# A change to a kernel

A Trainium2 kernel in Tile for eight cores. Each change is traced through the code before it is run; then its result is given, and at the end why.

## The inputs

From the reference program:

~~~python
kernel_name = 'mk_xattn_ffn_d1_seqx_r4_092552'
~~~

The reference program's inputs, by name, type and shape, before any split over the cores:

~~~text
x: bfloat16 [4, 512, 512]
ctx_1024: bfloat16 [4, 512, 256]
L0_xattn_Wq: bfloat16 [128, 256]
L0_xattn_bq: bfloat16 [128]
L0_xattn_Wk: bfloat16 [128, 256]
L0_xattn_bk: bfloat16 [128]
L0_ffn_ln1_w: bfloat16 [512]
L0_ffn_ln2_w: bfloat16 [512]
L0_ffn_wq: bfloat16 [512, 2048]
L0_ffn_wk: bfloat16 [512, 2048]
L0_ffn_wv: bfloat16 [512, 2048]
L0_ffn_wo: bfloat16 [2048, 512]
L0_ffn_gate_w: bfloat16 [16, 512]
L0_ffn_eg_w: bfloat16 [16, 352, 512]
L0_ffn_eu_w: bfloat16 [16, 352, 512]
L0_ffn_ed_w: bfloat16 [16, 512, 352]
L0_ffn_sg_w: bfloat16 [704, 512]
L0_ffn_su_w: bfloat16 [704, 512]
L0_ffn_sd_w: bfloat16 [512, 704]
~~~

## The kernel

This version passes the check below. Lines that stand in the diff are not repeated here, as marked.

~~~python
# ... lines 1 to 3 stand in the diff
    PhysicalAddress,
    get_dma_mask_from_physical,
    logical_to_physical_core_id,
)
F32 = mybir.dt.float32
F16 = mybir.dt.float16
BF16 = mybir.dt.bfloat16
I32 = mybir.dt.int32
AF = mybir.ActivationFunctionType
ALU = mybir.AluOpType
AX = mybir.AxisListType
P = 128
NH = 8
NE = 8
I = 352
I_START = (0, 128, 224)
BATCH = ("core_a", "core_b")
def input_shard_spec():
    return {
        "x": (BATCH, None, None),
        "ctx_1024": (BATCH, None, None),
        "L0_ffn_wq": (None, "hbm"),
        "L0_ffn_wk": (None, "hbm"),
        "L0_ffn_wv": (None, "hbm"),
        "L0_ffn_wo": ("hbm", None),
        "L0_ffn_eg_w": ("hbm", None, None),
        "L0_ffn_eu_w": ("hbm", None, None),
        "L0_ffn_ed_w": ("hbm", None, None),
        "L0_ffn_sg_w": ("hbm", None),
        "L0_ffn_su_w": ("hbm", None),
        "L0_ffn_sd_w": (None, "hbm"),
    }
def phys(logical, node):
    return logical_to_physical_core_id(logical, node, trn_type="TRN2")
def route(arm, rank):
    dst = phys(arm.logical - arm.logical % 8 + rank, arm.node_id_4)
    pa = PhysicalAddress.from_phys(dst)
    return dict(pid=pa.pnc, routing_id=pa.rid, dma_engine_mask=get_dma_mask_from_physical(arm.pa.phys, dst))
def kernel(tc, ins, outs):
    nc = tc.nc
    V, S, G, T, SP = nc.vector, nc.scalar, nc.gpsimd, nc.tensor, nc.sync
    W = {k.replace("L0_ffn_", "").replace("L0_xattn_", "xa_"): v for k, v in ins.items()}
    out = outs[0]
    with (
        tc.tile_pool(name="const", bufs=1) as cp,
        tc.tile_pool(name="weights", bufs=1) as wp,
        tc.tile_pool(name="acts", bufs=1) as ap,
        tc.tile_pool(name="work", bufs=2) as kp,
        tc.psum_pool(name="mm", bufs=6) as mm,
        tc.psum_pool(name="acc", bufs=1) as accp,
# ... lines 54 to 59 stand in the diff
        ctxT = ap.tile([P, 2, 512], BF16, name="ctxT")
        SP.dma_start_transpose(out=ctxT[:], in_=W["ctx_1024"][0])
        x_sb = ap.tile([P, 4, 512], BF16, name="x_sb")
        for c in range(2):
            S.dma_start(out=x_sb[:, 2 * c:2 * c + 2],
                        in_=W["x"][0, c * 256:(c + 1) * 256].rearrange("(t p) d -> p t d", p=P))
        xab = cp.tile([P, 2], BF16, name="xab")
# ... lines 67 to 72 stand in the diff
        for j, nm in enumerate(("wq", "wk", "wv")):
# ... lines 74 to 107 stand in the diff
        for t in (idb, id16):
# ... lines 109 to 116 stand in the diff
        ones = cp.tile([P, P], F16, name="ones")
        tri = cp.tile([P, P], F16, name="tri")
        G.memset(ones[:], 1.0)
        G.affine_select(out=tri[:], in_=ones[:], compare_op=ALU.is_ge, fill=0.0, base=0,
                        pattern=[[1, P]], channel_multiplier=-1)
        iota_i = kp.tile([P, P], I32, name="iota_i", tag="qT", bufs=3)
# ... lines 123 to 221 stand in the diff
        iscale = float(1.0 / np.sqrt(np.float32(128)))
        qTs, probs, aos, aoTs = {}, {}, {}, {}
        def v_proj(t, n):
            ps = bank([P, 512])
            for k in range(4):
                T.matmul(ps[:], lhsT=hT[:, k, t * P:(t + 1) * P],
                         rhs=wqkv[2][:, k, n * 512:(n + 1) * 512], start=k == 0, stop=k == 3)
            (S.copy if n else V.tensor_copy)(v[:, t, n * 512:(n + 1) * 512], ps[:])
        def st_proj(c, hd):
            tok = slice(c * 256, (c + 1) * 256)
            ps = bank([P, 2, 256])
            for j in range(2):
                for k in range(4):
                    T.matmul(ps[:, j], lhsT=wqkv[j][:, k, hd * P:(hd + 1) * P], rhs=hT[:, k, tok],
                             start=k == 0, stop=k == 3)
            qT = kp.tile([P, 256], F16, name="qT", bufs=3)
# ... lines 238 to 243 stand in the diff
                q0, n = (2 * c + i) * P, (2 * c + i + 1) * P
                ps = bank([P, 512])
                T.matmul(ps[:, :n], lhsT=qT[:, i * P:(i + 1) * P], rhs=kT[:, hd, :n], start=True, stop=False)
                T.matmul(ps[:, q0:n], lhsT=idb[:], rhs=mask[:], start=False, stop=True)
                p = kp.tile([P, 512], F16, name="prob", tag=f"prob{i}", bufs=3)
# ... lines 249 to 257 stand in the diff
            for i in range(2):
                for j in range(2 * c + i + 1):
                    T.transpose(ps[:, j, i * P:(i + 1) * P], probs[c, hd, i][:, j * P:(j + 1) * P], id16[:])
            pT = kp.tile([P, 4, 256], F16, name="pT", bufs=2)
            V.tensor_copy(pT[:, 0:nk - 1], ps[:, 0:nk - 1])
            S.copy(pT[:, nk - 1, P:], ps[:, nk - 1, P:])
            probs[c, hd] = pT
        def st_av(c, hd):
            nk = 2 * c + 2
            pT = probs.pop((c, hd))
            if hd == 0:
                aoTs[c] = ap.tile([P, NH, 256], F16, name="aoT")
            if hd % 2 == 0:
                aos[c] = bank([P, 2, 256])
            ao = aos[c]
            for j in range(nk):
                q0 = P if j == nk - 1 else 0
# ... lines 275 to 281 stand in the diff
                for hd in range(NH):
# ... lines 283 to 289 stand in the diff
        prec = ap.tile([P, 2, 512], BF16, name="prec", tag="ctxT")
        own = ap.tile([P, 2, 512], BF16, name="own", tag="qk")
# ... lines 292 to 377 stand in the diff
            t = t[:, :a * b].rearrange("p (a b) -> p a b", a=a)
# ... lines 379 to 398 stand in the diff
            gp, up = bank([P, 3, P]), bank([P, 3, P])
            for wt, dst in ((g, gp), (u, up)):
                for it, i0 in enumerate(I_START):
# ... lines 402 to 408 stand in the diff
        def ex_down(c, e):
            _, _, d, _, do = expert(e)
# ... lines 411 to 437 stand in the diff
                    extra[s]()
        attention(range(0, 12))
        out_proj(0)
        with tc.collective(replica_groups=[list(range(8))], sems=2, shared_outs=[recvb[:]]) as cc:
            def exchange(c):
# ... lines 443 to 463 stand in the diff
                           shared_outs=[prec[:], gath[0][:], gath[1][:]]) as cc:
            def finish(c):
                for i, t in enumerate(range(2 * c, 2 * c + 2)):
                    V.scalar_tensor_tensor(out=fin[:, t], in0=x1[:, t], scalar=0.5, in1=accs[c][i][:],
                                           op0=ALU.mult, op1=ALU.add)
                for arm in tc.SwitchCoreId([mybir.EngineType.Pool], n=512):
                    r = arm.logical % 8
                    t = 2 * c + 1 - r % 2
                    cc.remote_dma(prec[:, c:c + 1], fin[:, t:t + 1], remote_sem=cc.sems[c], **route(arm, r ^ 1))
                cc.wait_inc(cc.sems[c], 16, acquire=[prec[:, c:c + 1]], expected_ns=3000)
                V.tensor_tensor(out=own[:, c], in0=fin[:, bass.ds(2 * c + half, 1)], in1=prec[:, c:c + 1], op=ALU.add)
                for arm in tc.SwitchCoreId([mybir.EngineType.Pool], n=512):
                    r = arm.logical % 8
                    cc.remote_dma(gath[c][:, r:r + 1], own[:, c:c + 1], remote_sem=cc.sems[2 + c], **route(arm, 0))
                    if r == 0:
                        total = sum(
                            bin(get_dma_mask_from_physical(phys(arm.logical + q, arm.node_id_4), arm.pa.phys)).count("1")
                            for q in range(8)
                        )
                        cc.wait_inc(cc.sems[2 + c], total, acquire=[gath[c][:]])
                for hf in range(2):
                    SP.dma_start(
# ... lines 486 to 493 stand in the diff
~~~

## The check

Each version is built for the chip and then run in the instruction-level simulator with its race detector on. The run must end, and the outputs must be finite and agree with the reference within bounds. A version can fail by a data race, a semaphore race, a deadlock, NaN or inf, wrong values, a read of memory that it has not written, or a refusal by the build. The simulator fills memory that was never written with NaN and refuses most reads of bytes that still belong to an earlier tile. Tile gives a tile its slot at its first write; tiles of one tag take their slots in the order in which the code first writes them, while other ready work may be reordered; a deadlock over slots is found when the kernel is built.

## Change 1, to the kernel above

~~~diff
--- before.py
+++ after.py
@@ -1,3 +1,4 @@
+import contextlib
 import numpy as np
 from concourse import bass, mybir
 from concourse.libnrt import (
@@ -54,6 +55,9 @@
     ):
         def bank(shape, dt=F32):
             return mm.tile(shape, dt, name="bank", tag="bank")
+        stack = contextlib.ExitStack()
+        E = mybir.EngineType
+        stack.enter_context(tc.manual_schedule(engines={E.PE, E.Pool, E.DVE, E.Activation, E.SP}))
         xaw = cp.tile([P, 2, 256], BF16, name="xaw", tag="ln2")
         S.dma_start(out=xaw[:, 0], in_=W["xa_Wq"][:, :])
         S.dma_start(out=xaw[:, 1], in_=W["xa_Wk"][:, :])
@@ -67,6 +71,8 @@
         with nc.allow_non_contiguous_dma(reason="bias columns"):
             G.dma_start(out=xab[:, 0:1], in_=W["xa_bq"][:].rearrange("(p o) -> p o", o=1))
             G.dma_start(out=xab[:, 1:2], in_=W["xa_bk"][:].rearrange("(p o) -> p o", o=1))
+        xT = ap.tile([P, 4, 512], BF16, name="xT", tag="xnT")
+        SP.dma_start_transpose(out=xT[:], in_=W["x"][0])
         ln1 = cp.tile([P, 512], BF16, name="ln1")
         SP.dma_start(out=ln1[:], in_=W["ln1_w"][:].partition_broadcast(P))
         wqkv = []
@@ -74,34 +80,41 @@
             t = wp.tile([P, 4, 1024], BF16, name=nm)
             SP.dma_start(out=t[:], in_=W[nm].rearrange("(k p) n -> p k n", p=P))
             wqkv.append(t)
-        wo = wp.tile([P, 8, 512], BF16, name="wo")
-        SP.dma_start(out=wo[:], in_=W["wo"].rearrange("(k p) n -> p k n", p=P))
-        ln2 = cp.tile([P, 512], BF16, name="ln2", tag="ln2")
-        SP.dma_start(out=ln2[:], in_=W["ln2_w"][:].partition_broadcast(P))
         gateT = wp.tile([P, 4, 16], BF16, name="gateT")
         SP.dma_start_transpose(out=gateT[:], in_=W["gate_w"][:, :])
+        ln2 = cp.tile([P, 512], BF16, name="ln2", tag="ln2")
+        wo = wp.tile([P, 8, 512], BF16, name="wo")
         gT, uT, dT = [], [], []
-        for j in range(5):
-            n = 1 if j == 0 else 2
+        for j in range(3):
+            n = 1 if j == 0 else 4
             g = wp.tile([P, 4, n * I], BF16, name=f"gT{j}")
             u = wp.tile([P, 4, n * I], BF16, name=f"uT{j}")
             d = wp.tile([P, 3, n * 512], BF16, name=f"dT{j}")
             if j == 0:
                 src = (W["sg_w"][:, :], W["su_w"][:, :], W["sd_w"][:, :])
             else:
-                es = slice(2 * j - 2, 2 * j)
+                es = slice(4 * j - 4, 4 * j)
                 src = tuple(W[k][es].rearrange("e a b -> (e a) b") for k in ("eg_w", "eu_w", "ed_w"))
+            if j == 2:
+                SP.dma_start(out=ln2[:], in_=W["ln2_w"][:].partition_broadcast(P))
+                SP.dma_start(out=wo[:], in_=W["wo"].rearrange("(k p) n -> p k n", p=P))
+            SP.dma_start_transpose(out=d[:, 2:3], in_=src[2][:, 224:352])
+            SP.dma_start_transpose(out=d[:, 0:2], in_=src[2][:, 0:256])
             SP.dma_start_transpose(out=g[:], in_=src[0])
             SP.dma_start_transpose(out=u[:], in_=src[1])
-            SP.dma_start_transpose(out=d[:, 0:2], in_=src[2][:, 0:256])
-            SP.dma_start_transpose(out=d[:, 2:3], in_=src[2][:, 224:352])
-            G.memset(d[0:32, 2, :], 0.0)
             gT.append(g), uT.append(u), dT.append(d)
+        def clear_overlap(j):
+            G.memset(dT[j][0:32, 2, :], 0.0)
         def expert(e):
             if e is None:
                 return gT[0], uT[0], dT[0], 0, 0
-            j, o = e // 2 + 1, e % 2
+            j, o = e // 4 + 1, e % 4
             return gT[j], uT[j], dT[j], o * I, o * 512
+        dummy = kp.tile([P, 512], BF16, name="dummy", tag="prob1", bufs=3)
+        V.memset(dummy[:], 0.0)
+        warm = bank([P, 512])
+        for n in range(7):
+            T.matmul(warm[:], lhsT=dummy[:, :P], rhs=dummy[:], start=True, stop=True)
         id16 = cp.tile([P, P], F16, name="id16")
         idb = cp.tile([P, P], BF16, name="idb")
         mask = cp.tile([P, P], BF16, name="mask")
@@ -109,8 +122,78 @@
             G.memset(t[:], 0.0)
             G.affine_select(out=t[:], in_=t[:], compare_op=ALU.not_equal, fill=1.0, base=0,
                             pattern=[[-1, P]], channel_multiplier=1)
-        mhalf = cp.tile([P, 4], F32, name="mhalf")
-        G.memset(mhalf[:], -0.5)
+        mhalf = cp.tile([P, 8], F32, name="mhalf")
+        G.memset(mhalf[:, 0:4], -0.5)
+        G.memset(mhalf[:, 4:8], 0.5)
+        xawT = kp.tile([P, 2, 2, P], BF16, name="xawT", tag="prob0", bufs=3)
+        ps = bank([P, 2, 2, P], BF16)
+        for j in range(2):
+            for c in range(2):
+                T.transpose(ps[:, j, c], xaw[:, j, c * P:(c + 1) * P], idb[:])
+        V.tensor_copy(xawT[:, 0], ps[:, 0])
+        S.copy(xawT[:, 1], ps[:, 1])
+        xabf = cp.tile([P, 2], F32, name="xabf")
+        V.tensor_copy(xabf[:], xab[:])
+        stat = ap.tile([P, 4, 2], F32, name="stat")
+        def x_stats(t):
+            bs = kp.tile([P, 6], F32, name="bs")
+            V.bn_stats(out=bs[:], in_=x_sb[:, t])
+            V.bn_aggr(out=stat[:, t], in_=bs[:])
+        x_stats(0)
+        qk = ap.tile([P, 2, 512], F16, name="qk")
+        for j in range(2):
+            ps = bank([P, 512])
+            for c in range(2):
+                T.matmul(ps[:], lhsT=xawT[:, j, c], rhs=ctxT[:, c], start=c == 0, stop=c == 1)
+            if j:
+                V.tensor_scalar(out=qk[:, j], in0=ps[:], scalar1=xabf[:, j:j + 1], scalar2=None, op0=ALU.add)
+            else:
+                S.activation(out=qk[:, j], in_=ps[:], func=AF.Identity, bias=xabf[:, j:j + 1], scale=1.0)
+        att = ap.tile([P, 4, 512], F16, name="att")
+        sts, eps = [], []
+        for m in range(4):
+            ps = bank([P, 512])
+            T.matmul(ps[:], lhsT=qk[:, 0, m * P:(m + 1) * P], rhs=qk[:, 1], start=True, stop=True)
+            st = kp.tile([P, 3], F32, name="xa_st", bufs=4)
+            sts.append(st), eps.append(ps)
+        x_stats(1)
+        for m in range(4):
+            V.tensor_reduce(out=sts[m][:, 0:1], in_=eps[m][:], axis=AX.X, op=ALU.max, negate=True)
+            S.activation(out=att[:, m], in_=eps[m][:], func=AF.Exp, bias=sts[m][:, 0:1], scale=1.0,
+                         accum_out=sts[m][:, 1:2])
+            if m < 2:
+                x_stats(2 + m)
+        base = ap.tile([P, 4], F32, name="base")
+        sig = ap.tile([P, 4], F32, name="sig")
+        rstd = ap.tile([P, 4], F32, name="rstd")
+        V.tensor_scalar(out=base[:], in0=stat[:, :, 1], scalar1=1e-5, scalar2=None, op0=ALU.add)
+        G.tensor_tensor(out=sig[:], in0=base[:], in1=mhalf[:, 4:8], op=ALU.pow)
+        G.tensor_tensor(out=rstd[:], in0=base[:], in1=mhalf[:, 0:4], op=ALU.pow)
+        attT = ap.tile([P, 4, 512], F16, name="attT")
+        tps = [bank([P, 2, 512], F16) for _ in range(2)]
+        for m in range(4):
+            V.reciprocal(sts[m][:, 2:3], sts[m][:, 1:2])
+            V.tensor_scalar(out=att[:, m], in0=att[:, m], scalar1=sts[m][:, 2:3], scalar2=None, op0=ALU.mult)
+            for k in range(4):
+                T.transpose(tps[k // 2][:, k % 2, m * P:(m + 1) * P], att[:, m, k * P:(k + 1) * P], id16[:])
+        diag = kp.tile([P, 4, P], F16, name="diag", tag="prob1", bufs=3)
+        for t in range(4):
+            V.tensor_scalar(out=diag[:, t], in0=id16[:], scalar1=sig[:, t:t + 1], scalar2=None, op0=ALU.mult)
+        for k in range(4):
+            (S.copy if k % 2 else V.tensor_copy)(attT[:, k], tps[k // 2][:, k % 2])
+        x1ps = []
+        for t in range(4):
+            ps = bank([P, 512]) if t < 2 else accp.tile([P, 512], F32, name=f"acc{t % 2}")
+            T.matmul(ps[:], lhsT=diag[:, t], rhs=x_sb[:, t], start=True, stop=False)
+            for k in range(4):
+                T.matmul(ps[:], lhsT=xT[:, k, t * P:(t + 1) * P], rhs=attT[:, k], start=False, stop=k == 3)
+            x1ps.append(ps)
+        shift = ap.tile([P, 4], F32, name="shift")
+        V.scalar_tensor_tensor(out=shift[:], in0=stat[:, :, 0], scalar=-1.0, in1=rstd[:], op0=ALU.mult, op1=ALU.mult)
+        eps11 = ap.tile([P, 4], F32, name="eps11")
+        eps5 = ap.tile([P, 4], F32, name="eps5")
+        V.tensor_scalar(out=eps11[:], in0=base[:], scalar1=1e-11, scalar2=None, op0=ALU.mult)
+        V.tensor_scalar(out=eps5[:], in0=base[:], scalar1=1e-5, scalar2=None, op0=ALU.mult)
         G.memset(mask[:], 0.0)
         G.affine_select(out=mask[:], in_=mask[:], compare_op=ALU.is_ge, fill=-1e9, base=0,
                         pattern=[[-1, P]], channel_multiplier=1)
@@ -123,99 +206,61 @@
         iota = cp.tile([P, P], F16, name="iota")
         G.iota(iota_i[:], pattern=[[1, P]], base=1, channel_multiplier=0)
         G.tensor_copy(iota[:], iota_i[:])
-        xabf = cp.tile([P, 2], F32, name="xabf")
-        V.tensor_copy(xabf[:], xab[:])
-        def pow_mhalf(dst, src, mul, add, n):
-            t = kp.tile([P, 4], F32, name="rs_t")
-            G.tensor_scalar(out=t[:, :n], in0=src, scalar1=mul, scalar2=add, op0=ALU.mult, op1=ALU.add)
-            G.tensor_tensor(out=dst, in0=t[:, :n], in1=mhalf[:, :n], op=ALU.pow)
-            return t
-        xawT = kp.tile([P, 2, 2, P], BF16, name="xawT", tag="prob0", bufs=3)
-        ps = bank([P, 2, 2, P], BF16)
-        for j in range(2):
-            for c in range(2):
-                T.transpose(ps[:, j, c], xaw[:, j, c * P:(c + 1) * P], idb[:])
-        V.tensor_copy(xawT[:], ps[:])
-        stat = ap.tile([P, 4, 2], F32, name="stat")
-        rstd = ap.tile([P, 4], F32, name="rstd")
-        def x_stats(ts):
-            for t in ts:
-                bs = kp.tile([P, 6], F32, name="bs")
-                V.bn_stats(out=bs[:], in_=x_sb[:, t])
-                V.bn_aggr(out=stat[:, t], in_=bs[:])
-        qk = ap.tile([P, 2, 512], F16, name="qk")
-        for j in range(2):
-            ps = bank([P, 512])
-            for c in range(2):
-                T.matmul(ps[:], lhsT=xawT[:, j, c], rhs=ctxT[:, c], start=c == 0, stop=c == 1)
-            if j:
-                V.tensor_scalar(out=qk[:, j], in0=ps[:], scalar1=xabf[:, j:j + 1], scalar2=None, op0=ALU.add)
-            else:
-                S.activation(out=qk[:, j], in_=ps[:], func=AF.Identity, bias=xabf[:, j:j + 1], scale=1.0)
-        x_stats(range(4))
-        pow_mhalf(rstd[:], stat[:, :, 1], 1.0, 1e-5, 4)
-        att = ap.tile([P, 4, 512], F16, name="att")
-        xn = ap.tile([P, 4, 512], F16, name="xn")
-        for m in range(4):
-            ps = bank([P, 512])
-            T.matmul(ps[:], lhsT=qk[:, 0, m * P:(m + 1) * P], rhs=qk[:, 1], start=True, stop=True)
-            st = kp.tile([P, 3], F32, name="xa_st", bufs=4)
-            V.tensor_reduce(out=st[:, 0:1], in_=ps[:], axis=AX.X, op=ALU.max, negate=True)
-            S.activation(out=att[:, m], in_=ps[:], func=AF.Exp, bias=st[:, 0:1], scale=1.0, accum_out=st[:, 1:2])
-            V.reciprocal(st[:, 2:3], st[:, 1:2])
-            V.tensor_scalar(out=att[:, m], in0=att[:, m], scalar1=st[:, 2:3], scalar2=None, op0=ALU.mult)
-        for t in range(4):
-            G.tensor_scalar(out=xn[:, t], in0=x_sb[:, t], scalar1=stat[:, t, 0:1],
-                            scalar2=rstd[:, t:t + 1], op0=ALU.subtract, op1=ALU.mult) if t % 2 else \
-                V.tensor_scalar(out=xn[:, t], in0=x_sb[:, t], scalar1=stat[:, t, 0:1],
-                                scalar2=rstd[:, t:t + 1], op0=ALU.subtract, op1=ALU.mult)
-        xnT = ap.tile([P, 4, 512], F16, name="xnT")
-        attT = ap.tile([P, 4, 512], F16, name="attT")
-        for dst, src, ev in ((xnT, xn, (S.copy, S.copy)), (attT, att, (V.tensor_copy, S.copy))):
-            for half in range(2):
-                ps = bank([P, 2, 512], F16)
-                for kk in range(2):
-                    k = 2 * half + kk
-                    for t in range(4):
-                        T.transpose(ps[:, kk, t * P:(t + 1) * P], src[:, t, k * P:(k + 1) * P], id16[:])
-                ev[half](dst[:, 2 * half:2 * half + 2], ps[:])
         x1 = ap.tile([P, 4, 512], F16, name="x1")
         y = ap.tile([P, 4, 512], F16, name="y")
         hT = ap.tile([P, 4, 512], F16, name="hT", tag="att")
         stat2 = ap.tile([P, 4, 2], F32, name="stat2")
         f1 = ap.tile([P, 4], F32, name="f1")
-        x1ps = []
-        for t in range(4):
-            ps = bank([P, 512]) if t < 2 else accp.tile([P, 512], F32, name=f"acc{t % 2}")
-            T.matmul(ps[:], lhsT=idb[:], rhs=x_sb[:, t], start=True, stop=False)
-            for k in range(4):
-                T.matmul(ps[:], lhsT=xnT[:, k, t * P:(t + 1) * P], rhs=attT[:, k], start=False, stop=k == 3)
-            x1ps.append(ps)
-        def norm1(c):
+        t2 = ap.tile([P, 4], F32, name="t2")
+        h1s = {}
+        def norm1_stat(t):
+            bs = kp.tile([P, 6], F32, name="bs")
+            V.bn_stats(out=bs[:], in_=x1ps[t][:])
+            V.bn_aggr(out=stat2[:, t], in_=bs[:])
+        def norm1_f(c):
+            cs = slice(2 * c, 2 * c + 2)
+            V.scalar_tensor_tensor(out=t2[:, cs], in0=stat2[:, cs, 1], scalar=1.0 + 1e-6, in1=eps11[:, cs],
+                                   op0=ALU.mult, op1=ALU.add)
+            G.tensor_tensor(out=f1[:, cs], in0=t2[:, cs], in1=mhalf[:, 0:2], op=ALU.pow)
+        def norm1_h(c):
+            h = h1s[c] = kp.tile([P, 2, 512], F16, name="h", tag="h2", bufs=2)
+            nb = kp.tile([P, 1], F32, name="nb")
+            t = 2 * c + 1
+            V.scalar_tensor_tensor(out=nb[:], in0=stat2[:, t, 0:1], scalar=-1.0, in1=f1[:, t:t + 1],
+                                   op0=ALU.mult, op1=ALU.mult)
+            S.activation(out=y[:, t], in_=x1ps[t][:], func=AF.Identity, bias=nb[:], scale=f1[:, t:t + 1])
+            V.tensor_scalar(out=y[:, t - 1], in0=x1ps[t - 1][:], scalar1=stat2[:, t - 1, 0:1],
+                            scalar2=f1[:, t - 1:t], op0=ALU.subtract, op1=ALU.mult)
+            for i in range(2):
+                V.tensor_tensor(out=h[:, i], in0=y[:, 2 * c + i], in1=ln1[:], op=ALU.mult)
+        def norm1_trans(c):
+            ps = bank([P, 4, 256], F16)
+            for i in range(2):
+                for k in range(4):
+                    T.transpose(ps[:, k, i * P:(i + 1) * P], h1s[c][:, i, k * P:(k + 1) * P], id16[:])
+            cols = slice(c * 256, (c + 1) * 256)
+            V.tensor_copy(hT[:, 0:2, cols], ps[:, 0:2])
+            S.copy(hT[:, 2:4, cols], ps[:, 2:4])
+        def norm1_res(c):
             cs = slice(2 * c, 2 * c + 2)
             for t in range(2 * c, 2 * c + 2):
-                bs = kp.tile([P, 6], F32, name="bs")
-                V.bn_stats(out=bs[:], in_=x1ps[t][:])
-                V.bn_aggr(out=stat2[:, t], in_=bs[:])
-            var = stat2[:, cs, 1]
-            t2 = pow_mhalf(f1[:, cs], var, 1.0 + 1e-6, 1e-11, 2)
-            h = kp.tile([P, 2, 512], F16, name="h", tag="h2", bufs=2)
-            hps = bank([P, 4, 256], F16)
-            for i, t in enumerate(range(2 * c, 2 * c + 2)):
-                V.tensor_scalar(out=y[:, t], in0=x1ps[t][:], scalar1=stat2[:, t, 0:1],
-                                scalar2=f1[:, t:t + 1], op0=ALU.subtract, op1=ALU.mult)
-                S.copy(x1[:, t], x1ps[t][:])
-                V.tensor_tensor(out=h[:, i], in0=y[:, t], in1=ln1[:], op=ALU.mult)
-                for k in range(4):
-                    T.transpose(hps[:, k, i * P:(i + 1) * P], h[:, i, k * P:(k + 1) * P], id16[:])
-            S.copy(hT[:, :, c * 256:(c + 1) * 256], hps[:])
+                S.activation(out=x1[:, t], in_=x1ps[t][:], func=AF.Identity, bias=shift[:, t:t + 1],
+                             scale=rstd[:, t:t + 1])
             rs = kp.tile([P, 2], F32, name="rs")
-            pow_mhalf(rs[:], var, 1.0, 1e-5, 2)
-            G.tensor_tensor(out=rs[:], in0=rs[:], in1=t2[:, :2], op=ALU.mult)
+            G.tensor_tensor(out=rs[:], in0=stat2[:, cs, 1], in1=eps5[:, cs], op=ALU.add)
+            G.tensor_tensor(out=rs[:], in0=rs[:], in1=mhalf[:, 0:2], op=ALU.pow)
+            G.tensor_tensor(out=rs[:], in0=rs[:], in1=t2[:, cs], op=ALU.mult)
             G.tensor_tensor(out=rs[:], in0=rs[:], in1=f1[:, cs], op=ALU.mult)
             for i, t in enumerate(range(2 * c, 2 * c + 2)):
                 G.tensor_scalar(out=y[:, t], in0=y[:, t], scalar1=rs[:, i:i + 1], scalar2=None, op0=ALU.mult)
-        norm1(0)
+        norm1_stat(0)
+        norm1_stat(1)
+        norm1_f(0)
+        norm1_stat(2)
+        norm1_h(0)
+        norm1_trans(0)
+        norm1_stat(3)
+        norm1_f(1)
         kT = ap.tile([P, NH, 512], F16, name="kT")
         v = ap.tile([P, 4, 1024], F16, name="v")
         sendb = ap.tile([P, 4, 512], F16, name="sendb", tag="xnT")
@@ -238,6 +283,7 @@
             S.mul(qT[:], ps[:, 0], iscale)
             S.copy(kT[:, hd, tok], ps[:, 1])
             qTs[c, hd] = qT
+        sums = {}
         def st_score(c, hd):
             qT = qTs.pop((c, hd))
             for i in range(2):
@@ -249,9 +295,14 @@
                 st = kp.tile([P, 3], F32, name="at_st", bufs=6)
                 V.tensor_reduce(out=st[:, 0:1], in_=ps[:, :n], axis=AX.X, op=ALU.max, negate=True)
                 S.activation(out=p[:, :n], in_=ps[:, :n], func=AF.Exp, bias=st[:, 0:1], scale=1.0, accum_out=st[:, 1:2])
+                probs[c, hd, i] = p
+                sums[c, hd, i] = st
+        def st_norm(c, hd):
+            for i in range(2):
+                n = (2 * c + i + 1) * P
+                p, st = probs[c, hd, i], sums.pop((c, hd, i))
                 V.reciprocal(st[:, 2:3], st[:, 1:2])
                 V.tensor_scalar(out=p[:, :n], in0=p[:, :n], scalar1=st[:, 2:3], scalar2=None, op0=ALU.mult)
-                probs[c, hd, i] = p
         def st_trans(c, hd):
             nk = 2 * c + 2
             ps = bank([P, 4, 256], F16)
@@ -275,7 +326,7 @@
                 T.matmul(ao[:, hd % 2, q0:], lhsT=v[:, j, hd * P:(hd + 1) * P], rhs=pT[:, j, q0:],
                          start=j == 0, stop=j == nk - 1)
             if hd % 2:
-                V.tensor_copy(aoTs[c][:, hd - 1:hd + 1], ao[:])
+                S.copy(aoTs[c][:, hd - 1:hd + 1], ao[:])
         def out_proj(c):
             for i in range(2):
                 ps = bank([P, 512])
@@ -283,7 +334,7 @@
                     T.matmul(ps[:], lhsT=aoTs[c][:, hd, i * P:(i + 1) * P], rhs=wo[:, hd], start=hd == 0, stop=hd == NH - 1)
                 (S.copy if i else V.tensor_copy)(sendb[:, 2 * c + i], ps[:])
         half = V.snap(V.partition_id() % 2)
-        recvb = ap.tile([P, 4, 512], F16, name="recvb", tag="xn")
+        recvb = ap.tile([P, 4, 512], F16, name="recvb")
         G.memset(recvb[:], 0.0)
         h2T = ap.tile([P, 2, 4, 256], F16, name="h2T", tag="x_sb")
         fin = ap.tile([P, 4, 512], BF16, name="fin", tag="att")
@@ -292,86 +343,101 @@
         G.memset(prec[:], 0.0)
         selWT = [kp.tile([P, NE, 256], F16, name="selWT0", bufs=1),
                  ap.tile([P, NE, 256], F16, name="selWT1", tag="attT")]
-        moe = kp.tile([P, 2688], BF16, name="moe", bufs=1)
+        moe = kp.tile([P, 3456], BF16, name="moe", bufs=1)
         xg = [wp.tile([P, 4, 2, 512], F16, name="xg0", tag="wq"),
               None]
         h2s, cwls, posms = {}, {}, {}
-        def norm2(c):
+        sy, x2s, r2s = {}, {}, {}
+        def norm2_pre(c):
+            for t in range(2 * c, 2 * c + 2):
+                sy[t] = kp.tile([P, 512], F32, name=f"x2_{t % 2}", bufs=1)
+                G.tensor_tensor(out=sy[t][:], in0=sendb[:, t], in1=y[:, t], op=ALU.add)
+        def norm2_sum(c):
             ms = kp.tile([P, 2], F32, name="ms")
-            x2s = []
-            h2 = kp.tile([P, 2, 512], F16, name="h2", bufs=2)
+            h2s[c] = kp.tile([P, 2, 512], F16, name="h2", bufs=2)
             for i, t in enumerate(range(2 * c, 2 * c + 2)):
-                x2 = kp.tile([P, 512], F32, name=f"x2_{i}", bufs=1)
-                x2s.append(x2)
-                G.tensor_tensor(out=x2[:], in0=sendb[:, t], in1=recvb[:, t], op=ALU.add)
-                G.tensor_tensor(out=x2[:], in0=x2[:], in1=y[:, t], op=ALU.add)
-                S.activation(out=h2[:, i], in_=x2[:], func=AF.Square, accum_out=ms[:, i:i + 1])
-            r = kp.tile([P, 2], F32, name="r_x2")
-            pow_mhalf(r[:], ms[:], 1.0 / 512, 1e-6, 2)
+                V.tensor_tensor(out=sy[t][:], in0=sy[t][:], in1=recvb[:, t], op=ALU.add)
+                S.activation(out=h2s[c][:, i], in_=sy[t][:], func=AF.Square, accum_out=ms[:, i:i + 1])
+            r = r2s[c] = kp.tile([P, 2], F32, name="r_x2")
+            rt = kp.tile([P, 2], F32, name="r_t")
+            G.tensor_scalar(out=rt[:], in0=ms[:], scalar1=1.0 / 512, scalar2=1e-6, op0=ALU.mult, op1=ALU.add)
+            G.tensor_tensor(out=r[:], in0=rt[:], in1=mhalf[:, 0:2], op=ALU.pow)
+        def norm2_h(c):
+            for i, t in enumerate(range(2 * c, 2 * c + 2)):
+                V.scalar_tensor_tensor(out=h2s[c][:, i], in0=sy[t][:], scalar=r2s[c][:, i:i + 1], in1=ln2[:],
+                                       op0=ALU.mult, op1=ALU.mult)
+            for t in range(2 * c, 2 * c + 2):
+                G.tensor_tensor(out=x1[:, t], in0=x1[:, t], in1=sy[t][:], op=ALU.add)
+        def norm2_trans(c):
             ps = bank([P, 4, 256], F16)
             for i in range(2):
-                V.scalar_tensor_tensor(out=h2[:, i], in0=x2s[i][:], scalar=r[:, i:i + 1], in1=ln2[:],
-                                       op0=ALU.mult, op1=ALU.mult)
                 for k in range(4):
-                    T.transpose(ps[:, k, i * P:(i + 1) * P], h2[:, i, k * P:(k + 1) * P], id16[:])
-            V.tensor_copy(h2T[:, c], ps[:])
-            for i, t in enumerate(range(2 * c, 2 * c + 2)):
-                G.tensor_tensor(out=x1[:, t], in0=x1[:, t], in1=x2s[i][:], op=ALU.add)
-            h2s[c] = h2
+                    T.transpose(ps[:, k, i * P:(i + 1) * P], h2s[c][:, i, k * P:(k + 1) * P], id16[:])
+            S.copy(h2T[:, c], ps[:])
+        msks, cwhs, wsl = {}, {}, {}
         def router(c):
-            msk = kp.tile([P, 2, NE], F16, name="msk")
-            for i in range(2):
-                lg = bank([P, 16])
+            msk = msks[c] = kp.tile([P, 2, NE], F16, name="msk")
+            lg = bank([P, 2, 16])
+            for i in range(2):
                 for k in range(4):
-                    T.matmul(lg[:], lhsT=h2T[:, c, k, i * P:(i + 1) * P], rhs=gateT[:, k], start=k == 0, stop=k == 3)
-                top = kp.tile([P, 8], F32, name="top")
-                V.max(out=top[:], in_=lg[:])
-                nm = kp.tile([P, 1], F32, name="nm")
-                V.tensor_scalar(out=nm[:], in0=top[:, 0:1], scalar1=-1.0, scalar2=None, op0=ALU.mult)
-                ex = kp.tile([P, 16], F32, name="ex")
-                S.activation(out=ex[:], in_=lg[:], func=AF.Exp, bias=nm[:], scale=1.0)
-                cw = kp.tile([P, 16], F32, name="cw")
-                sm = kp.tile([P, 2], F32, name="sm")
-                V.scalar_tensor_tensor(out=cw[:], in0=lg[:], scalar=top[:, 5:6], in1=ex[:],
-                                       op0=ALU.is_ge, op1=ALU.mult, accum_out=sm[:, 0:1])
-                V.reciprocal(sm[:, 1:2], sm[:, 0:1])
-                cwl = kp.tile([P, NE], F32, name="cwl", bufs=4)
-                V.tensor_scalar(out=cwl[:], in0=cw[:, bass.ds(half * NE, NE)], scalar1=sm[:, 1:2], scalar2=None, op0=ALU.mult)
-                V.tensor_scalar(out=msk[:, i], in0=cwl[:], scalar1=0.0, scalar2=None, op0=ALU.is_gt)
-                pp = bank([P, NE])
+                    T.matmul(lg[:, i], lhsT=h2T[:, c, k, i * P:(i + 1) * P], rhs=gateT[:, k], start=k == 0, stop=k == 3)
+            top = kp.tile([P, 2, 8], F32, name="top")
+            ex = kp.tile([P, 2, 16], F32, name="ex")
+            cw = kp.tile([P, 2, 16], F32, name="cw")
+            sm = kp.tile([P, 2, 2], F32, name="sm")
+            nm = kp.tile([P, 2], F32, name="nm")
+            cwl = cwls[c] = kp.tile([P, 2, NE], F32, name="cwl")
+            cwhs[c] = kp.tile([P, 2, NE], F16, name="cwh")
+            for i in range(2):
+                V.max(out=top[:, i], in_=lg[:, i])
+            V.tensor_scalar(out=nm[:], in0=top[:, :, 0], scalar1=-1.0, scalar2=None, op0=ALU.mult)
+            for i in range(2):
+                S.activation(out=ex[:, i], in_=lg[:, i], func=AF.Exp, bias=nm[:, i:i + 1], scale=1.0)
+                V.scalar_tensor_tensor(out=cw[:, i], in0=lg[:, i], scalar=top[:, i, 5:6], in1=ex[:, i],
+                                       op0=ALU.is_ge, op1=ALU.mult, accum_out=sm[:, i, 0:1])
+            V.reciprocal(sm[:, :, 1], sm[:, :, 0])
+            for i in range(2):
+                V.tensor_scalar(out=cwl[:, i], in0=cw[:, i, bass.ds(half * NE, NE)], scalar1=sm[:, i, 1:2], scalar2=None,
+                                op0=ALU.mult)
+            V.tensor_scalar(out=msk[:], in0=cwl[:], scalar1=0.0, scalar2=None, op0=ALU.is_gt)
+        def router_pos(c):
+            posm = posms[c] = kp.tile([P, 2, NE], F32, name="posm")
+            pp = bank([P, 2, NE])
+            for i in range(2):
                 for a in range(i + 1):
-                    T.matmul(pp[:], lhsT=(tri if a == i else ones)[:], rhs=msk[:, a], start=a == 0, stop=a == i)
-                posm = kp.tile([P, NE], F32, name="posm", bufs=4)
-                V.tensor_tensor(out=posm[:], in0=pp[:], in1=msk[:, i], op=ALU.mult)
-                cwls[c, i], posms[c, i] = cwl, posm
-        def dispatch(c):
-            sel = kp.tile([P, 2, NE, P], F16, name="sel", bufs=1)
-            selW = kp.tile([P, 2, NE, P], F16, name="selW", bufs=1)
-            for gr in range(2):
+                    T.matmul(pp[:, i], lhsT=(tri if a == i else ones)[:], rhs=msks[c][:, a], start=a == 0, stop=a == i)
+            V.tensor_tensor(out=posm[:], in0=pp[:], in1=msks[c][:], op=ALU.mult)
+            V.tensor_copy(cwhs[c][:], cwls[c][:])
+        def select(c, gr):
+            if gr == 0:
+                sels[c] = kp.tile([P, 2, NE, P], F16, name="sel", bufs=2)
+            for i in range(2):
+                for e in range(4 * gr, 4 * gr + 4):
+                    V.tensor_scalar(out=sels[c][:, i, e], in0=iota[:], scalar1=posms[c][:, i, e:e + 1], scalar2=None,
+                                    op0=ALU.is_equal)
+        def gather(c, gr):
+            for k in range(4):
+                ps = bank([P, 512])
                 for i in range(2):
-                    for e in range(4 * gr, 4 * gr + 4):
-                        V.tensor_scalar(out=sel[:, i, e], in0=iota[:], scalar1=posms[c, i][:, e:e + 1], scalar2=None,
-                                        op0=ALU.is_equal)
-                for k in range(4):
-                    ps = bank([P, 512])
-                    for i in range(2):
-                        T.matmul(ps[:], lhsT=h2s[c][:, i, k * P:(k + 1) * P],
-                                 rhs=sel[:, i, 4 * gr:4 * gr + 4].rearrange("p e s -> p (e s)"),
-                                 start=i == 0, stop=i == 1)
-                    (S.copy if k % 2 else V.tensor_copy)(xg[c][:, k, gr], ps[:])
-            for gr in range(2):
-                for i in range(2):
-                    for e in range(4 * gr, 4 * gr + 4):
-                        V.tensor_scalar(out=selW[:, i, e], in0=iota[:], scalar1=posms[c, i][:, e:e + 1],
-                                        scalar2=cwls[c, i][:, e:e + 1], op0=ALU.is_equal, op1=ALU.mult)
-            selWs[c] = selW
+                    T.matmul(ps[:], lhsT=h2s[c][:, i, k * P:(k + 1) * P],
+                             rhs=sels[c][:, i, 4 * gr:4 * gr + 4].rearrange("p e s -> p (e s)"),
+                             start=i == 0, stop=i == 1)
+                (V.tensor_copy if k == 1 else S.copy)(xg[c][:, k, gr], ps[:])
         def scatter(c, gr):
+            if gr == 0:
+                wsl[c] = kp.tile([P, NE], F32, name="wsl")
             ps = bank([P, 4, 256], F16)
             for e in range(4):
                 for i in range(2):
-                    T.transpose(ps[:, e, i * P:(i + 1) * P], selWs[c][:, i, 4 * gr + e], id16[:])
-            (S.copy if gr else V.tensor_copy)(selWT[c][:, 4 * gr:4 * gr + 4], ps[:])
-        selWs = {}
+                    T.transpose(ps[:, e, i * P:(i + 1) * P], sels[c][:, i, 4 * gr + e], id16[:])
+            S.copy(selWT[c][:, 4 * gr:4 * gr + 4], ps[:])
+            ps = bank([P, 4])
+            for e in range(4):
+                for i in range(2):
+                    T.matmul(ps[:, e:e + 1], lhsT=sels[c][:, i, 4 * gr + e], rhs=cwhs[c][:, i, 4 * gr + e:4 * gr + e + 1],
+                             start=i == 0, stop=i == 1)
+            V.tensor_copy(wsl[c][:, 4 * gr:4 * gr + 4], ps[:])
+        sels = {}
         accs = {}
         def glu(dst, g, u, a, b):
             t = kp.tile([P, 512], F32, name="tanh", bufs=2)
@@ -379,20 +445,23 @@
             S.activation(out=t, in_=g, func=AF.Tanh, scale=0.5)
             V.scalar_tensor_tensor(out=t, in0=t, scalar=1.0, in1=g, op0=ALU.add, op1=ALU.mult)
             V.scalar_tensor_tensor(out=dst, in0=t, scalar=0.5, in1=u, op0=ALU.mult, op1=ALU.mult)
-        def shared(c):
+        def shared_up(c):
             g, u, d, _, _ = expert(None)
-            accs[c] = [accp.tile([P, 512], F32, name=f"acc{i}") for i in range(2)]
             b0, b1, b2 = (bank([P, 2, 256]) for _ in range(3))
             for wt, dst in ((g, (b0[:, 0], b0[:, 1], b1[:, 0])), (u, (b2[:, 0], b2[:, 1], b1[:, 1]))):
                 for it, i0 in enumerate(I_START):
                     for k in range(4):
                         T.matmul(dst[it], lhsT=wt[:, k, i0:i0 + P], rhs=h2T[:, c, k], start=k == 0, stop=k == 3)
-            hh = moe[:, 0:768].rearrange("p (t n) -> p t n", t=3)
+            hh = moe[:, 2688:3456].rearrange("p (t n) -> p t n", t=3)
             glu(hh[:, 0:2], b0[:], b2[:], 2, 256)
             glu(hh[:, 2:3], b1[:, 0:1], b1[:, 1:2], 1, 256)
+            hhs[c] = hh
+        def shared_down(c):
+            d = expert(None)[2]
+            accs[c] = [accp.tile([P, 512], F32, name=f"acc{i}") for i in range(2)]
             for i in range(2):
                 for it in range(3):
-                    T.matmul(accs[c][i][:], lhsT=hh[:, it, i * P:(i + 1) * P], rhs=d[:, it], start=it == 0, stop=False)
+                    T.matmul(accs[c][i][:], lhsT=hhs[c][:, it, i * P:(i + 1) * P], rhs=d[:, it], start=it == 0, stop=False)
         hhs, ys = {}, {}
         def ex_up(c, e):
             g, u, d, io, do = expert(e)
@@ -402,7 +471,7 @@
                     for k in range(4):
                         T.matmul(dst[:, it], lhsT=wt[:, k, io + i0:io + i0 + P],
                                  rhs=xg[c][:, k, e // 4, (e % 4) * P:(e % 4 + 1) * P], start=k == 0, stop=k == 3)
-            o = 1536 + 384 * (e % 3)
+            o = 1536 + 384 * ((c * NE + e) % 3)
             hh = moe[:, o:o + 384].rearrange("p (t n) -> p t n", t=3)
             glu(hh, gp[:], up[:], 3, P)
             hhs[c, e] = hh
@@ -411,27 +480,31 @@
             ps = bank([P, 512])
             for it in range(3):
                 T.matmul(ps[:], lhsT=hhs[c, e][:, it], rhs=d[:, it, do:do + 512], start=it == 0, stop=it == 2)
-            o = 512 * (e % 3)
+            o = 512 * ((c * NE + e) % 3)
             ys[c, e] = moe[:, o:o + 512]
-            (S.copy if e % 2 else V.tensor_copy)(ys[c, e], ps[:])
+            S.mul(ys[c, e], ps[:], wsl[c][:, e:e + 1])
         def ex_combine(c, e):
             for i in range(2):
                 T.matmul(accs[c][i][:], lhsT=selWT[c][:, e, i * P:(i + 1) * P], rhs=ys[c, e],
                          start=False, stop=e == NE - 1)
-        def experts(c, hooks):
-            for s in range(NE + 3):
-                for lag, stage in ((0, ex_up), (1, ex_down), (3, ex_combine)):
-                    if 0 <= s - lag < NE:
-                        stage(c, s - lag)
-                if s in hooks:
-                    hooks[s]()
         items = [(c, hd) for c in range(2) for hd in range(NH)]
-        extra = {1: lambda: [v_proj(t, n) for n in range(2) for t in range(2)], 2: lambda: norm1(1)}
-        for n in range(4):
-            extra[5 + n] = lambda n=n: v_proj(2 + n // 2, n % 2)
+        extra = {
+            0: lambda: (v_proj(0, 0), norm1_h(1), norm1_trans(1)),
+            1: lambda: (v_proj(1, 0), norm1_res(0), clear_overlap(0), norm1_res(1)),
+            3: lambda: v_proj(0, 1),
+            4: lambda: v_proj(1, 1),
+            5: lambda: v_proj(2, 0),
+            6: lambda: v_proj(3, 0),
+            7: lambda: v_proj(2, 1),
+            8: lambda: (v_proj(3, 1), clear_overlap(1), clear_overlap(2)),
+            14: lambda: norm2_sum(0),
+            15: lambda: norm2_h(0),
+            16: lambda: norm2_trans(0),
+            17: lambda: router(0),
+        }
         def attention(steps):
             for s in steps:
-                for lag, stage in ((0, st_proj), (1, st_score), (3, st_trans), (4, st_av)):
+                for lag, stage in ((0, st_proj), (1, st_score), (2, st_trans), (1, st_norm), (3, st_av)):
                     if 0 <= s - lag < len(items):
                         stage(*items[s - lag])
                 if s in extra:
@@ -443,21 +516,44 @@
                 cs = slice(2 * c, 2 * c + 2)
                 for arm in tc.SwitchCoreId([mybir.EngineType.Pool], n=512):
                     cc.remote_dma(recvb[:, cs], sendb[:, cs], remote_sem=cc.sems[c], **route(arm, (arm.logical % 8) ^ 1))
+                norm2_pre(c)
                 cc.wait_inc(cc.sems[c], 16, acquire=[recvb[:, cs]], expected_ns=4000)
             exchange(0)
-            attention(range(12, 16))
-            norm2(0)
-            router(0)
-            dispatch(0)
-            attention(range(16, 20))
+            attention(range(12, 19))
             out_proj(1)
+            router_pos(0)
             exchange(1)
         xg[1] = wp.tile([P, 4, 2, 512], F16, name="xg1", tag="wo")
         gath = [wp.tile([P, 8, 512], BF16, name=f"gath{c}", tag=t) for c, t in enumerate(("wk", "wv"))]
-        shared(0)
-        for gr in range(2):
-            scatter(0, gr)
-        experts(0, {2: lambda: norm2(1), 3: lambda: router(1), 4: lambda: dispatch(1)})
+        select(0, 0)
+        shared_up(0)
+        select(0, 1)
+        gather(0, 0)
+        shared_down(0)
+        gather(0, 1)
+        work = [(c, e) for c in range(2) for e in range(NE)]
+        hooks = {
+            0: lambda: (scatter(0, 0), norm2_sum(1), scatter(0, 1)),
+            1: lambda: norm2_h(1),
+            2: lambda: norm2_trans(1),
+            3: lambda: router(1),
+            4: lambda: (router_pos(1), select(1, 0)),
+            5: lambda: (select(1, 1), gather(1, 0)),
+            6: lambda: gather(1, 1),
+            7: lambda: scatter(1, 0),
+            8: lambda: scatter(1, 1),
+            9: lambda: shared_up(1),
+        }
+        def experts(steps):
+            for s in steps:
+                for lag, stage in ((0, ex_up), (1, ex_down), (3, ex_combine)):
+                    if 0 <= s - lag < len(work):
+                        if (lag, s - lag) == (3, NE):
+                            shared_down(1)
+                        stage(*work[s - lag])
+                if s in hooks:
+                    hooks[s]()
+        experts(range(0, 11))
         for c in range(2):
             G.memset(gath[c][:], 0.0)
         with tc.collective(replica_groups=[list(range(8))], sems=4, stream="out",
@@ -486,8 +582,6 @@
                         out=out.rearrange("b (c h p) d -> c h p b d", c=2, h=2)[c, hf],
                         in_=gath[c].rearrange("p (b h) d -> p h b d", h=2)[:, hf])
             finish(0)
-            shared(1)
-            for gr in range(2):
-                scatter(1, gr)
-            experts(1, {})
+            experts(range(11, 19))
+            stack.close()
             finish(1)
~~~

### Trace

1. Hunks in order.
 - `manual_schedule` over five engines.
 - `xT` (tag `xnT`) loaded by a transposing DMA.
 - Expert weights regrouped 1+4+4; `ln2` and `wo` loads moved to j == 2; the zeroing deferred to `clear_overlap`.
 - `dummy` warm-up matmuls.
 - `mhalf` widened; cross attention and norm1 rewritten with `sig`, `base`, `shift`, `eps11`, `eps5`.
 - `st_norm` split from `st_score`.
 - `recvb` under its own tag; `moe` 2688 to 3456.
 - norm2, router, dispatch and shared split, `selW` replaced by `wsl`.
 - Experts run as one 16-item pipeline; `stack.close()` before `finish(1)`.

2. Does the algebra hold? Old: x1 = x + ((x-mu)*rstd)@attT. Each softmax row sums to 1, so the mu term is the constant mu*rstd. New PSUM is sig*x + x@attT with sig = base^0.5, and `norm1_res` applies scale `rstd` and bias -mu*rstd, which gives the same x1. PSUM variance is base times the old one, so t2 gains base, f1 gains rstd, and y is unchanged. `rs` multiplies (var+eps5)^-0.5, t2 and f1: rstd*base*rstd = 1. Values agree.

3. Do the weight indices match? Expert e=5 gives j=2, o=1, and es for j=2 is 4:8. `g` is [P,4,1408], offset 352; `d` is [P,3,2048], offset 512. `d[:,2]` holds columns 224..351, and partitions 0..31 duplicate 224..255; `clear_overlap` zeroes them. Calls fall at steps 1 and 8, before `shared_down(0)` and the first `ex_down`. Closed by that program order and Tile's dependencies.

4. Can fixed queue order deadlock over the six banks? Early tiles: warm, xawT's ps, two qk, four eps, two tps, then x1ps[0] and x1ps[1]. Each reuse waits for a reader written earlier, or, for `warm`, which is never read, for its matmuls. x1ps[0:2] stay live until `norm1_res(0)` in extra[1], while norm1_trans(0), st_proj(0,0), v_proj(0,0), norm1_trans(1), st_proj(0,1), two scores and v_proj(1,0) need banks. Would one of these land on x1ps[0]'s slot? A strict rotation would put st_proj(0,1) there and ACT would wait behind itself. Slots come from a free pool, however, so the four others recycle: each has its evacuating copies directly after it. x1ps[2:4] use acc0/acc1, freed by `norm1_res(1)` long before `shared_down(0)`.

5. Attention order at step s: proj s, score s-1, trans s-2, norm s-1, av s-3. Item 0: score at 1, norm at 1, trans at 2, av at 3. Normalisation precedes transposition. `prob` has three slots with two live. v columns 0:512 of tiles 0 and 1 exist by step 1; heads 4..7 begin at step 7 and have them by 4. Item 8 reaches av at 11, and the last v_proj is at 8. The last step, 18, finishes item 15. `aoTs[1]` is first written at step 12, after `out_proj(0)`.

6. Does a tag reuse block a queue? `ln2` on SP waits for `xaw`'s transposes, which need ACT's loads and `idb` from Pool and, in PE's order, the warm-up matmuls on V's memset `dummy`. `xT` ends before `sendb`; `att` ends before hT's first write. `sy[2]` waits for `sy[0]`, whose readers (Square, norm2_h, x1 add) come by step 15, before `exchange(1)`. No cycle.

7. Exchange: `norm2_pre` sits between send and wait and touches only sendb, y and x2. `norm2_sum(0)` at step 14 follows `wait_inc` with `acquire=[recvb[:, cs]]`, so V's new read is ordered. Semaphores and their counts are unchanged.

8. Expert pipeline: `wsl[0]` is written by hook 0 and read by ex_down at s=1; `wsl[1]` by hooks 7 and 8, read at s=9. xg[1] is filled by hooks 5 and 6, read at s=8. ys slot (c*8+e)%3: item n is written at n+1, combined at n+3, overwritten at n+4. Shared `hh` has its own columns 2688:3456. The first range ends at s=10, combining (0,7); `finish(0)` then reads accs[0]; at s=11 `shared_down(1)` runs before combine (1,0). The accumulator groups are not interleaved.

9. Is `wsl` right? sel is [token, slot]; with cwh [token,1] the two-i group gives each slot's weight. The columns of `ps` are consecutive finished groups in one bank; the next `start` clears bits, not data, as the Trainium skill's PSUM page says. Scaling ys by slot equals the old weighted selection up to rounding. `S.mul` with a [P,1] fp32 factor is ACT's per-partition scale.

10. Operands: Pool's new operations touch SBUF only (`stat2`, `base`, `sendb`, `y`). PSUM is read by V, ACT. `diag` F16 with `x_sb` BF16 mixes 16-bit types as `hT` with `wqkv` already does. `dummy` is memset before PE reads it, and `warm` is never read.

11. Space in bytes per partition.
 - weights: 24576+8192+128+25344+25344+27648 = 111232.
 - acts: 53248 large + 320 small = 53568.
 - const: 3680.
 - work: prob 6144, qT 1536, h2 4096, pT 4096, selWT0 4096, moe 6912, x2 4096, sel 8192, tanh 4096, about 1920 small, so 45184.

 The sum is 213664 with every small tile rounded to 32 bytes, and about 212944 unrounded. The Trainium skill's SBUF page gives about 208 KiB, 212992. The old kernel rounds to 211424. The margin is inside the rounding: 672 bytes over or 48 under, against a limit stated as approximate. This stays open.

12. Weighing: values, order, slots and semaphores close. The riskiest new access is V's read of `recvb`, closed by the acquiring `wait_inc`. The remaining doubt is a build refusal for space, which the approximate limit cannot settle. The forecast is that the version passes, with that refusal as the main alternative.

Verdict before the run: it passes the check (chance of passing: 66 in 100).

### Result

The version was refused by the build.

~~~text
ValueError: Not enough space for pool "work" with 44.125 kb per partition, max_allocated=0 in MemoryType.SB. There was 43.3125 kb per partition left
Pool allocated at kernel.py:66
~~~

## Trying a fix

Step 11 found this: pool "work" needs 44.125 kb, its 45184 bytes, against 43.3125 kb left, so 832 bytes are missing. `sel` with `bufs=2` costs 4096 bytes more than one slot, and `scatter(0, 1)` ends its first use before `select(1, 0)`.

~~~diff
--- before.py
+++ after.py
@@ -411,5 +411,5 @@
         def select(c, gr):
             if gr == 0:
-                sels[c] = kp.tile([P, 2, NE, P], F16, name="sel", bufs=2)
+                sels[c] = kp.tile([P, 2, NE, P], F16, name="sel", bufs=1)
             for i in range(2):
                 for e in range(4 * gr, 4 * gr + 4):
~~~

The pool falls by 4096 bytes to 41088, or 40.125 kb, under the 43.3125 kb left. The new wait is safe under the fixed order: `select(1, 0)` in hook 4 overwrites the slot after the last reads by PE in hook 0, so no queue waits on later work. The remaining risk is a second fault that the refusal hid, in bank slots or in the new schedule; the trace's checks of those look sound. Chance of passing: 84 in 100.

The patched version passed the check.

The run confirms that one `sel` slot makes the program fit and that the values and fixed order pass the check; the patched version was not run on a chip. The patch cures the fault, and gives up a second `sel` slot. The growth of `moe` is another place to mend.

## Why change 1 failed

The rule is the message's own: a pool must fit into what the pools before it left. By Tile's pool rules each SBUF tile counts padded to 32 bytes per partition.

The second `sel` slot is not what grew: before the change `sel` and `selW` held 4096 bytes each. `moe` went from 5376 to 6912 bytes, 1536 more. In "work", `ex`, `cw`, `top`, `cwh`, `wsl`, `nb` and `r_t`, less `rs_t`, add 512. In "acts", `base`, `sig`, `shift`, `eps11`, `eps5` and `t2` add 192 and shrink what is left. That makes 2240.

The earlier version fitted because it had 1408 bytes spare, less than the growth of `moe` alone.

On a chip. The build refuses this version, so no program exists and nothing reaches a chip.

The trace in hindsight. Step 11 reached the place and then left it open. It set "672 bytes over or 48 under" side by side, as if padding were optional. Only the padded sum counts, and 213664 exceeds the 212992 that the step itself took as the limit. The excess in the message is 160 bytes more than 672; the page's limit is only approximate, and the printed lines do not say where those 160 bytes go.

The same step's 211424 for the old kernel was a usable calibration that went unused: growth of 2240 against at most 1568 bytes below 212992. Step 12 then called the refusal a remaining doubt and forecast a pass against its own padded sum. The order and values that the other steps argued for passed the check in the patched version, which differs only in the slots of `sel`.

To carry over. When a change enlarges a tile, or adds tiles or slots, in a nearly full SBUF, add up every pool with each tile padded to 32 bytes per partition, and let that padded sum, not an unrounded one, decide against the usable space.
